# Software-pipelined row maximum on the Vector engine, reordered exp on the Scalar engine, and reworked layernorm statistics in the adjacency-attention kernel

A Trainium2 kernel in raw Bass, reviewed for correctness before it was run.

## The reference

~~~python
import numpy as np
import jax
import jax.numpy as jnp
def _softmax(x, axis=-1):
    return jax.nn.softmax(x, axis=axis)
def _gelu(x):
    return jax.nn.gelu(x, approximate=True)
def _silu(x):
    return jax.nn.silu(x)
def _sigmoid(x):
    return jax.nn.sigmoid(x)
def _layernorm(x, axis=-1, eps=1e-05):
    m = jnp.mean(x, axis=axis, keepdims=True)
    v = jnp.var(x, axis=axis, keepdims=True)
    return (x - m) / jnp.sqrt(v + eps)
def _scatter_add(tgt, idx, src, axis=0):
    return tgt.at[idx].add(src)
def _segment_sum(src, seg, n):
    return jax.ops.segment_sum(src, seg, n)
kernel_name = 'mk_adj_preln_d1_adj_r2_b2a7dd'
def setup_inputs(seed: int=0):
    np.random.seed(seed)
    _w = jnp.asarray
    def _rec_inputs():
        import jax
        import jax.numpy as jnp
        _gk = jax.random.key(seed)
        x = 7.22e-05 + 1 * jax.random.normal(jax.random.fold_in(_gk, 1), (4096, 512), jnp.float32)
        _a = jax.random.bernoulli(jax.random.fold_in(_gk, 2), 0.00195312, (4096, 4096))
        _a = jnp.logical_or(_a, jnp.swapaxes(_a, -1, -2))
        _a = jnp.logical_or(_a, jnp.eye(4096, dtype=bool))
        _af = _a.astype(jnp.float32)
        adj = _af
        return (x, adj)
    x, adj = _rec_inputs()
    def _L0_gnn_setup():
        import jax, jax.numpy as jnp
        import numpy as np
        N = 4096
        D = 512
        key = jax.random.key(seed)
        ks = jax.random.split(key, 13)
        w_scale = 1.0 / np.sqrt(D)
        inp = {'query': jax.random.normal(ks[0], (N, D), dtype=jnp.float32), 'key': jax.random.normal(ks[1], (N, D), dtype=jnp.float32), 'value': jax.random.normal(ks[2], (N, D), dtype=jnp.float32), 'adj_matrix': jax.random.randint(ks[3], (N, N), 0, 2).astype(jnp.float32), 'Wq': jax.random.normal(ks[4], (D, D), dtype=jnp.float32) * w_scale, 'bq': jax.random.normal(ks[5], (D,), dtype=jnp.float32) * 0.01, 'Wk': jax.random.normal(ks[6], (D, D), dtype=jnp.float32) * w_scale, 'bk': jax.random.normal(ks[7], (D,), dtype=jnp.float32) * 0.01, 'Wv': jax.random.normal(ks[8], (D, D), dtype=jnp.float32) * w_scale, 'bv': jax.random.normal(ks[9], (D,), dtype=jnp.float32) * 0.01, 'Wm': jax.random.normal(ks[10], (D, D), dtype=jnp.float32) * w_scale, 'bm': jax.random.normal(ks[11], (D,), dtype=jnp.float32) * 0.01}
        return inp
    _L0_gnn_all = _L0_gnn_setup()
    _L0_gnn_in = {k: v for k, v in _L0_gnn_all.items() if k in ('key', 'value', 'Wq', 'bq', 'Wk', 'bk', 'Wv', 'bv', 'Wm', 'bm')}
    del _L0_gnn_all
    return {'x': x, 'adj': adj, 'L0_gnn_key': _L0_gnn_in['key'], 'L0_gnn_value': _L0_gnn_in['value'], 'L0_gnn_Wq': _L0_gnn_in['Wq'], 'L0_gnn_bq': _L0_gnn_in['bq'], 'L0_gnn_Wk': _L0_gnn_in['Wk'], 'L0_gnn_bk': _L0_gnn_in['bk'], 'L0_gnn_Wv': _L0_gnn_in['Wv'], 'L0_gnn_bv': _L0_gnn_in['bv'], 'L0_gnn_Wm': _L0_gnn_in['Wm'], 'L0_gnn_bm': _L0_gnn_in['bm']}
def reference(x, adj, L0_gnn_key, L0_gnn_value, L0_gnn_Wq, L0_gnn_bq, L0_gnn_Wk, L0_gnn_bk, L0_gnn_Wv, L0_gnn_bv, L0_gnn_Wm, L0_gnn_bm):
    import jax
    import jax.numpy as jnp
    def _L0_gnn_ref(query, key, value, adj_matrix, Wq, bq, Wk, bk, Wv, bv, Wm, bm):
        import jax, jax.numpy as jnp
        import numpy as np
        N = 4096
        D = 512
        q = query @ Wq.T + bq
        k = key @ Wk.T + bk
        v = value @ Wv.T + bv
        scale = q.shape[0] ** 0.5
        scores = jnp.einsum('nd,md->nm', q, k) / scale
        adj_scores = scores * adj_matrix
        adj_scores = jnp.where(jnp.abs(adj_scores) < 1e-05, -1000000000.0, adj_scores)
        prob = jax.nn.softmax(adj_scores, axis=-1)
        x = jnp.einsum('nm,md->nd', prob, v)
        return x @ Wm.T + bm
    h = jnp.maximum(_layernorm(x, axis=-1), 0.0)
    x = x + _L0_gnn_ref(h, L0_gnn_key, L0_gnn_value, adj, L0_gnn_Wq, L0_gnn_bq, L0_gnn_Wk, L0_gnn_bk, L0_gnn_Wv, L0_gnn_bv, L0_gnn_Wm, L0_gnn_bm)
    return x
_drawn_inputs = setup_inputs
def setup_inputs(seed=0):
    import zlib
    import numpy as np
    out = dict(_drawn_inputs(seed))
    spreads = {}
    factors = {'L0_gnn_bq': 64.0, 'L0_gnn_bk': 64.0, 'L0_gnn_bv': 6.089, 'L0_gnn_bm': 5.69}
    for name, (base, spread) in spreads.items():
        noise = np.random.default_rng([zlib.crc32(name.encode()), seed]).standard_normal(out[name].shape)
        drawn = base * np.exp(spread * noise) if base else spread * noise
        out[name] = jnp.asarray(drawn.astype(out[name].dtype))
    for name, factor in factors.items():
        out[name] = (out[name] * factor).astype(out[name].dtype)
    return out
~~~

## The kernel before

This version passed the check below.

~~~python
import concourse.bass as bass
from concourse import mybir
from contextlib import ExitStack
def adjacency_attention(nc, x, adj, key, value, Wq, bq, Wk, bk, Wv, bv, Wm, bm, out):
    fp32 = mybir.dt.float32
    fp16 = mybir.dt.float16
    i32 = mybir.dt.int32
    ALU = mybir.AluOpType
    ACT = mybir.ActivationFunctionType
    X = mybir.AxisListType.X
    ABSMAX = bass.bass_isa.ReduceOp.absmax
    P = 128
    N, D = x.shape
    M = key.shape[0]
    ND = D // P
    CW = 512
    CM = CW // P
    NC = M // CW
    NB = N // P
    STEPS = NB * NC
    PASS = 2 * NC
    NPASS = STEPS // PASS
    LAG_T = 9
    LAG_V = 10
    NPAIR = NC // 2
    ADJ_SLOTS = 4
    EPS = 1e-5
    ROOT = float(N) ** 0.5
    TOP = 8192.0
    PSCALE = 16384.0
    EXPONENT = 0x7F800000
    assert ROOT == 64.0 and NC == 8 and N % (2 * P) == 0 and M % CW == 0 and D == 4 * P
    ctx = ExitStack()
    with ctx:
        def sb(name, shape, dt=fp32):
            return ctx.enter_context(nc.sbuf_tensor(name, shape, dt))
        def sem(name):
            return ctx.enter_context(nc.semaphore(name))
        Kbuf = sb("Kbuf", [P, NC * 2048])
        Vbuf = sb("Vbuf", [P, M // P * D])
        Zbuf = sb("Zbuf", [P, 2, NC * CW])
        adjb = sb("adjb", [P, ADJ_SLOTS, CW])
        A_sb = sb("A_sb", [P, ND, D])
        B_sb = sb("B_sb", [P, ND, D])
        xq = sb("xq", [P, D])
        ho = sb("ho", [P, ND, P])
        osb = sb("osb", [P, D])
        xr = sb("xr", [P, D])
        qT = sb("qT", [P, 2, 2, ND, P], fp16)
        pT = sb("pT", [P, 2, 2, CM, P], fp16)
        drop = sb("drop", [P, CW])
        qbias = sb("qbias", [P, D])
        obias = sb("obias", [P, D])
        ident = sb("ident", [P, P])
        bqc = sb("bqc", [P, ND])
        bkc = sb("bkc", [P, ND])
        bvc = sb("bvc", [P, ND])
        wcol = sb("wcol", [P, ND + 1])
        kmax = sb("kmax", [P, NC])
        vsum = sb("vsum", [P, NC + 2])
        kst = sb("kst", [P, 7])
        vst = sb("vst", [P, 7])
        bn = sb("bn", [P, 6])
        mv = sb("mv", [P, 2])
        rstd = sb("rstd", [P, 2])
        mhalf = sb("mhalf", [P, 1])
        qst = sb("qst", [P, 4])
        rs = sb("rs", [P, 2, 4])
        unit = sb("unit", [P, 2])
        cmx = sb("cmx", [P, 2, NC])
        smx = sb("smx", [P, 2, 3])
        psums = sb("psums", [P, 2, NPAIR])
        rsum = sb("rsum", [P, 2])
        def bank(name):
            return ctx.enter_context(nc.psum_tensor(name, [P, 512], fp32))
        S = [bank("S0"), bank("S1")]
        T = [bank("T0"), bank("T1")]
        O = [bank("O0"), bank("O1")]
        M0, M1 = bank("M0"), bank("M1")
        z0, z1 = Zbuf[:, 0, :], Zbuf[:, 1, :]
        Wq_sb = z0[:, 0:2048].rearrange("p (k d) -> p k d", k=ND)
        Wk_sb = z0[:, 2048:4096].rearrange("p (k d) -> p k d", k=ND)
        bqrep = z1[:, 0:512].rearrange("p (k n) -> p k n", k=ND)
        bvrep = z1[:, 512:1024].rearrange("p (k n) -> p k n", k=ND)
        ones = z1[:, 1024:1152]
        bmrow = z1[0:1, 1152:1664]
        VW = M // P * D - 3 * 2048
        Wv_sb = Vbuf[:, VW:VW + 2048].rearrange("p (k d) -> p k d", k=ND)
        Wm_sb = Vbuf[:, VW + 2048:VW + 4096].rearrange("p (k d) -> p k d", k=ND)
        WmT = Vbuf[:, VW + 4096:VW + 6144].rearrange("p (k d) -> p k d", k=ND)
        V_CLEAR = 4
        assert (2 + CM * V_CLEAR) * D <= VW
        START = [S[0], S[1], T[0], T[1]]
        N_WEIGHT_BANKS = 3 * ND + 3
        V_FIRST = 2
        def k_stage(g):
            at = Kbuf[:, (g + 1) * 2048:(g + 2) * 2048] if g < NC - 1 else z1[:, 2048:4096]
            return at.rearrange("p (j d) -> p j d", j=CM)
        def k_pair(g, half, s):
            at = (g * 2 + half) * ND * CW + s * CW
            return Kbuf[:, :].bitcast(fp16)[:, at:at + CW]
        V_PARTS = [(g * CM, CM) for g in range(NC - 1)] + [(M // P - 4, 2), (M // P - 2, 1), (M // P - 1, 1)]
        def v_stage(j, n=1):
            if j >= M // P - 2:
                return (xr, osb)[j - (M // P - 2)][:, :]
            return Vbuf[:, (j + 2) * D:(j + 2 + n) * D]
        def v_pair(j, half):
            at = (2 * j + half) * D
            return Vbuf[:, :].bitcast(fp16)[:, at:at + D]
        def blk(ap, s):
            return ap[:, s * P:(s + 1) * P]
        w_in = [sem(f"w_in_{n}") for n in ("qk", "v", "m")]
        b_in = sem("b_in")
        k_in = [sem(f"k_in{g}") for g in range(NC)]
        v_in = [sem(f"v_in{g}") for g in range(len(V_PARTS))]
        x_in = sem("x_in")
        x2_in = sem("x2_in")
        adj_in = [sem(f"adj_in{s}") for s in range(ADJ_SLOTS)]
        stored = sem("stored")
        ident_ready = sem("ident_ready")
        reps_ready = sem("reps_ready")
        start_mm = sem("start_mm")
        start_free = sem("start_free")
        ones_ready = sem("ones_ready")
        kmax_ready = sem("kmax_ready")
        k_small = sem("k_small")
        k_all = sem("k_all")
        k_hi = sem("k_hi")
        v_small = sem("v_small")
        v_sum = sem("v_sum")
        v_all = sem("v_all")
        v_hi = sem("v_hi")
        v_ready = sem("v_ready")
        bn_ready = sem("bn_ready")
        stats_ready = sem("stats_ready")
        var_ready = sem("var_ready")
        rstd_ready = sem("rstd_ready")
        xn_ready = sem("xn_ready")
        xT_done = sem("xT_done")
        hT_ready = sem("hT_ready")
        qp_done = sem("qp_done")
        q_small = sem("q_small")
        q_scaled = sem("q_scaled")
        qTp_done = sem("qTp_done")
        q_hi = sem("q_hi")
        q_ready = sem("q_ready")
        scores_done = sem("scores_done")
        z1_ready = sem("z1_ready")
        abs_ready = sem("abs_ready")
        drop_ready = sem("drop_ready")
        cmax_ready = sem("cmax_ready")
        rowmax_ready = sem("rowmax_ready")
        smax_ready = sem("smax_ready")
        exp_done = sem("exp_done")
        pT_done = sem("pT_done")
        p_hi = sem("p_hi")
        p_lo = sem("p_lo")
        pv_done = sem("pv_done")
        rsum_ready = sem("rsum_ready")
        osb_ready = sem("osb_ready")
        oTp_done = sem("oTp_done")
        oT_ready = sem("oT_ready")
        outp_done = sem("outp_done")
        xr_ready = sem("xr_ready")
        res_ready = sem("res_ready")
        Q_SMALL = 8
        def wait(eng, s, v):
            if not (isinstance(v, int) and v <= 0):
                eng.wait_ge(s, v)
        class Step:
            def __init__(self, i, j):
                self.t, self.j, self.c, self.p = PASS * i + j, j, j % NC, (j // NC) % 2
                self.b = 2 * i + j // NC
                fixed = isinstance(i, int)
                t, b = (self.t, self.b) if fixed else (PASS + j, 2 + j // NC)
                late = fixed and i > 0
                self.has_scores = not late or t < STEPS
                self.has_T = t >= LAG_T and (not late or t - LAG_T < STEPS)
                self.has_V = t >= LAG_V and (not late or t - LAG_V < STEPS)
                self.has_prep = not late or b + 1 < NB
                self.has_exp = b >= 1 and (not late or b - 1 < NB)
                self.has_out = b >= 2 and (not late or b - 2 < NB)
                self.more_adj = not late or t + ADJ_SLOTS < STEPS
                self.more_x = not late or b + 2 < NB
                self.pair = NPAIR * 2 * i + (j - LAG_T) // 2
                self.adj_n = (PASS // ADJ_SLOTS) * i + j // ADJ_SLOTS
        LAST = LAG_V + 5
        def run(engine, step):
            for j in range(PASS):
                step(Step(0, j))
            with engine.Fori(1, NPASS - 1) as i:
                for j in range(PASS):
                    step(Step(i, j))
            for j in range(PASS):
                step(Step(NPASS - 1, j))
            for j in range(LAST):
                step(Step(NPASS, j))
        block = ctx.enter_context(nc.Block())
        @block.sync
        def _(sp):
            def load_adj(b, c, slot):
                sp.dma_start(adjb[:, slot, :], adj[bass.ds(b * P, P), c * CW:(c + 1) * CW])\
                    .then_inc(adj_in[slot], 16)
            kv = key.rearrange("(g j p) d -> g p j d", p=P, j=CM)
            vv = value.rearrange("(j p) d -> p j d", p=P)
            sp.dma_start(Wq_sb, Wq.rearrange("(p k) d -> p k d", k=ND)).then_inc(w_in[0], 16)
            sp.dma_start(Wk_sb, Wk.rearrange("(p k) d -> p k d", k=ND)).then_inc(w_in[0], 16)
            sp.dma_start(xq[:, :], x[0:P, :]).then_inc(x_in, 16)
            for g in range(NC):
                sp.dma_start(k_stage(g), kv[g, :, :, :]).then_inc(k_in[g], 16)
            sp.dma_start(Wv_sb, Wv.rearrange("(p k) d -> p k d", k=ND)).then_inc(w_in[1], 16)
            sp.dma_start(Wm_sb, Wm.rearrange("(k p) d -> p k d", p=P)).then_inc(w_in[2], 16)
            for t in range(ADJ_SLOTS):
                load_adj(0, t, t)
            for g, (j, m) in enumerate(V_PARTS):
                if g == V_CLEAR:
                    sp.wait_ge(start_mm, N_WEIGHT_BANKS)
                sp.dma_start(v_stage(j, m).rearrange("p (j d) -> p j d", j=m), vv[:, j:j + m, :])\
                    .then_inc(v_in[g], 16)
            sp.wait_ge(qTp_done, 1)
            sp.dma_start(xq[:, :], x[P:2 * P, :]).then_inc(x_in, 16)
            def step(s):
                if s.has_scores and s.more_adj:
                    wait(sp, z1_ready, s.t + 1)
                    load_adj(s.b + (s.c + ADJ_SLOTS) // NC, (s.c + ADJ_SLOTS) % NC, s.j % ADJ_SLOTS)
                if s.c == 0 and s.has_out:
                    o = s.b - 2
                    wait(sp, stored, 16 * o)
                    sp.dma_start(xr[:, :], x[bass.ds(o * P, P), :]).then_inc(x2_in, 16)
                if s.c == 6 and s.more_x:
                    wait(sp, qTp_done, s.b + 2)
                    sp.dma_start(xq[:, :], x[bass.ds((s.b + 2) * P, P), :]).then_inc(x_in, 16)
                if s.c == 7 and s.has_out:
                    o = s.b - 2
                    wait(sp, res_ready, o + 1)
                    sp.dma_start(out[bass.ds(o * P, P), :], xr[:, :]).then_inc(stored, 16)
            run(sp, step)
            sp.wait_ge(res_ready, NB)
            sp.dma_start(out[(NB - 1) * P:NB * P, :], xr[:, :]).then_inc(stored, 16)
            sp.wait_ge(stored, 16 * NB)
        @block.gpsimd
        def _(pool):
            pool.memset(ident[:, :], 0.0).then_inc(ident_ready, 1)
            pool.memset(mhalf[:, :], -0.5)
            pool.wait_ge(ident_ready, 1)
            pool.affine_select(out=ident[:, :], in_=ident[:, :], compare_op=ALU.not_equal, fill=1.0,
                               base=0, pattern=[[-1, P]], channel_multiplier=1).then_inc(ident_ready, 1)
            def rstd_of(n):
                wait(pool, stats_ready, n)
                nc.gpsimd.tensor_scalar(rstd[:, 0:1], mv[:, 1:2], EPS, None, ALU.add).then_inc(var_ready, 1)
                wait(pool, var_ready, n)
                nc.gpsimd.tensor_tensor(rstd[:, 1:2], rstd[:, 0:1], mhalf[:, :], ALU.pow).then_inc(rstd_ready, 1)
            rstd_of(1)
            pool.wait_ge(k_small, 1)
            nc.gpsimd.partition_all_reduce(kst[:, 1:2], kst[:, 0:1], P, ABSMAX).then_inc(k_all, 1)
            pool.wait_ge(v_small, 1)
            nc.gpsimd.partition_all_reduce(vst[:, 1:2], vst[:, 0:1], P, ABSMAX).then_inc(v_all, 1)
            def step(s):
                if s.c == 0 and s.has_prep:
                    rstd_of(s.b + 2)
                if s.c == 2 and s.has_out:
                    wait(pool, x2_in, 16 * (s.b - 1))
                    nc.gpsimd.tensor_tensor(xr[:, :], xr[:, :], obias[:, :], ALU.add).then_inc(xr_ready, 1)
            run(pool, step)
        @block.tensor
        def _(pe):
            def split_product(ps, lhs, rhs, start, stop):
                nc.tensor.matmul(ps, lhs[0], rhs[0], start=start, stop=False)
                nc.tensor.matmul(ps, lhs[0], rhs[1], start=False, stop=False)
                return nc.tensor.matmul(ps, lhs[1], rhs[0], start=False, stop=stop)
            def transpose_x(n):
                wait(pe, xn_ready, n)
                wait(pe, q_ready, n - 1)
                for s in range(ND):
                    last = nc.tensor.transpose(blk(M0, s), blk(xq, s), ident[:, :])
                last.then_inc(xT_done, 1)
            def project_q(n, out_before):
                wait(pe, hT_ready, n)
                for s in range(ND):
                    nc.tensor.matmul(M0[:, 0:1], ho[:, s, :], wcol[:, s:s + 1], start=(s == 0), stop=(s == ND - 1))
                wait(pe, res_ready, out_before)
                for s in range(ND):
                    last = nc.tensor.matmul(M1[:, :], ho[:, s, :], A_sb[:, s, :], start=(s == 0), stop=(s == ND - 1))
                last.then_inc(qp_done, 1)
            def transpose_q(n):
                wait(pe, q_scaled, n)
                for s in range(ND):
                    last = nc.tensor.transpose(blk(M0, s), blk(xq, s), ident[:, :])
                last.then_inc(qTp_done, 1)
            def free(n):
                wait(pe, start_free, n - 3)
            pe.wait_ge(w_in[0], 32)
            n = 0
            for s in range(ND):
                free(n)
                for k in range(ND):
                    last = nc.tensor.matmul(START[n % 4][:, :], Wq_sb[:, k, s * P:(s + 1) * P], Wk_sb[:, k, :],
                                            start=(k == 0), stop=(k == ND - 1))
                last.then_inc(start_mm, 1)
                n += 1
            free(n)
            pe.wait_ge(reps_ready, 1)
            for k in range(ND):
                last = nc.tensor.matmul(START[n % 4][:, :], bqrep[:, k, :], Wk_sb[:, k, :], start=(k == 0), stop=(k == ND - 1))
            last.then_inc(start_mm, 1)
            n += 1
            free(n)
            for s in range(ND + 1):
                for k in range(ND):
                    lhs = Wq_sb[:, k, s * P:(s + 1) * P] if s < ND else bqrep[:, k, :]
                    last = nc.tensor.matmul(START[n % 4][:, s:s + 1], lhs, bkc[:, k:k + 1], start=(k == 0), stop=(k == ND - 1))
            last.then_inc(start_mm, 1)
            n += 1
            pe.wait_ge(ident_ready, 2)
            transpose_x(1)
            pe.wait_ge(start_free, ND + 2)
            project_q(1, 0)
            pe.wait_ge(w_in[2], 16)
            wmv = Wm_sb.rearrange("f s (e k) -> f s k e", k=ND)
            for k in range(ND):
                free(n)
                for s in range(ND):
                    last = nc.tensor.transpose(blk(START[n % 4], s), wmv[:, s, k, :], ident[:, :])
                last.then_inc(start_mm, 1)
                n += 1
            pe.wait_ge(w_in[1], 16)
            for s in range(ND):
                free(n)
                if s == 0:
                    pe.wait_ge(start_free, n)
                for k in range(ND):
                    last = nc.tensor.matmul(START[n % 4][:, :], Wv_sb[:, k, s * P:(s + 1) * P], WmT[:, k, :],
                                            start=(k == 0), stop=(k == ND - 1))
                last.then_inc(start_mm, 1)
                n += 1
            free(n)
            for k in range(ND):
                nc.tensor.matmul(START[n % 4][:, :], bvrep[:, k, :], WmT[:, k, :], start=(k == 0), stop=False)
            nc.tensor.matmul(START[n % 4][:, :], ones[0:1, :], bmrow, start=False, stop=True).then_inc(start_mm, 1)
            n += 1
            assert n == N_WEIGHT_BANKS
            for g in range(NC):
                pe.wait_ge(k_in[g], 16)
                for s in range(ND):
                    free(n)
                    for m in range(CM):
                        last = nc.tensor.transpose(blk(START[n % 4], m), k_stage(g)[:, m, s * P:(s + 1) * P], ident[:, :])
                    last.then_inc(start_mm, 1)
                    n += 1
            transpose_q(1)
            pe.wait_ge(start_free, n)
            def step(s):
                if s.has_scores:
                    if s.c == 0:
                        wait(pe, q_ready, s.b + 1)
                    wait(pe, z1_ready, s.t - 1)
                    for f in range(ND):
                        last = split_product(S[s.j % 2][:, :], [qT[:, s.p, h, f, :] for h in range(2)],
                                             [k_pair(s.c, h, f) for h in range(2)], f == 0, f == ND - 1)
                    last.then_inc(scores_done, 1)
                if s.has_T:
                    ju = s.j - LAG_T
                    if ju % 2 == 0:
                        wait(pe, exp_done, s.pair + 1)
                    wait(pe, p_lo, s.t - LAG_T - 1)
                    probs = Zbuf[:, (ju // NC) % 2, (ju % NC) * CW:(ju % NC + 1) * CW]
                    for m in range(CM):
                        last = nc.tensor.transpose(blk(T[ju % 2], m), blk(probs, m), ident[:, :])
                    last.then_inc(pT_done, 1)
                if s.has_V:
                    jw = s.j - LAG_V
                    wait(pe, p_lo, s.t - LAG_V + 1)
                    if jw % NC == 0:
                        wait(pe, osb_ready, s.b - 2)
                    if isinstance(s.t, int) and s.t < PASS:
                        wait(pe, v_ready, (jw + 1) * CM if s.t < PASS - 1 else M // P)
                    for m in range(CM):
                        tile = (jw % NC) * CM + m
                        last = split_product(O[(jw // NC) % 2][:, :], [pT[:, jw % 2, h, m, :] for h in range(2)],
                                             [v_pair(tile, h) for h in range(2)],
                                             jw % NC == 0 and m == 0, jw % NC == NC - 1 and m == CM - 1)
                    last.then_inc(pv_done, 1)
                if s.c == 2 and s.has_prep:
                    transpose_x(s.b + 2)
                if s.c == 3 and s.has_prep:
                    project_q(s.b + 2, s.b - 2)
                if s.c == 4 and s.has_out:
                    o = s.b - 2
                    wait(pe, osb_ready, o + 1)
                    if s.has_prep:
                        wait(pe, q_small, Q_SMALL * (s.b + 1) + 1)
                    wait(pe, res_ready, o)
                    for f in range(ND):
                        last = nc.tensor.transpose(blk(M1, f), blk(osb, f), ident[:, :])
                    last.then_inc(oTp_done, 1)
                if s.c == 5 and s.has_prep:
                    transpose_q(s.b + 2)
                if s.c == 6 and s.has_out:
                    wait(pe, oT_ready, s.b - 1)
                    for f in range(ND):
                        last = nc.tensor.matmul(M1[:, :], ho[:, f, :], B_sb[:, f, :], start=(f == 0), stop=(f == ND - 1))
                    last.then_inc(outp_done, 1)
            run(pe, step)
        @block.scalar
        def _(act):
            act.dma_start(bqc[:, :], bq.rearrange("(p k) -> p k", k=ND)).then_inc(b_in, 16)
            act.dma_start(bkc[:, :], bk.rearrange("(p k) -> p k", k=ND)).then_inc(b_in, 16)
            act.dma_start(bvc[:, :], bv.rearrange("(p k) -> p k", k=ND)).then_inc(b_in, 16)
            act.dma_start(bmrow, bm.rearrange("(a n) -> a n", a=1)).then_inc(b_in, 16)
            def h_T(n, out_before):
                wait(act, xT_done, n)
                wait(act, outp_done, out_before)
                nc.scalar.activation(ho[:, :, :].rearrange("p s n -> p (s n)"), M0[:, :], ACT.Relu).then_inc(hT_ready, 1)
            def q_high(n, p):
                wait(act, qTp_done, n)
                nc.scalar.activation(qT[:, p, 0, :, :].rearrange("p s n -> p (s n)"), M0[:, :], ACT.Copy).then_inc(q_hi, 1)
            n = 0
            def out_of(dst, width=512, scale=1.0):
                nonlocal n
                act.wait_ge(start_mm, n + 1)
                nc.scalar.activation(dst, START[n % 4][:, 0:width], ACT.Copy, scale=scale).then_inc(start_free, 1)
                n += 1
            for s in range(ND):
                out_of(A_sb[:, s, :])
            out_of(qbias[:, :])
            out_of(wcol[:, :], ND + 1, 1.0 / ROOT)
            h_T(1, 0)
            for k in range(ND):
                out_of(WmT[:, k, :])
            for s in range(ND):
                out_of(B_sb[:, s, :])
            out_of(obias[:, :])
            act.wait_ge(k_small, 5)
            for g in range(NC):
                for s in range(ND):
                    act.wait_ge(start_mm, n + 1)
                    nc.scalar.activation(k_pair(g, 0, s), START[n % 4][:, :], ACT.Copy,
                                         scale=kst[:, 4:5]).then_inc(k_hi, 1)
                    n += 1
            q_high(1, 0)
            for g, (j, m) in enumerate(V_PARTS):
                act.wait_ge(v_in[g], 16)
                if g > 0:
                    act.wait_ge(v_sum, g)
                scrap = pT[:, :, :, :, :].rearrange("p a b m n -> p (a b m n)")[:, 0:m * D]
                nc.scalar.activation(scrap, v_stage(j, m), ACT.Abs, scale=2.0 ** -14,
                                     accum_out=vsum[:, g:g + 1]).then_inc(v_sum, 1)
            def value_high(j):
                if j == 0:
                    act.wait_ge(v_small, 5)
                if j >= 2:
                    act.wait_ge(v_ready, j - 1)
                nc.scalar.activation(v_pair(j, 0), v_stage(j), ACT.Copy, scale=vst[:, 4:5]).then_inc(v_hi, 1)
            def step(s):
                if s.c % 2 == 0 and s.has_exp:
                    k, pp = s.c // 2, 1 - s.p
                    if k == 0:
                        wait(act, smax_ready, 2 * s.b)
                    at = Zbuf[:, pp, 2 * k * CW:2 * (k + 1) * CW]
                    nc.scalar.activation(at, at, ACT.Exp, bias=smx[:, pp, 1:2], scale=smx[:, pp, 2:3],
                                         accum_out=psums[:, pp, k:k + 1]).then_inc(exp_done, 1)
                if s.has_T:
                    ju = s.j - LAG_T
                    wait(act, pT_done, s.t - LAG_T + 1)
                    wait(act, pv_done, s.t - LAG_T - 1)
                    nc.scalar.activation(pT[:, ju % 2, 0, :, :].rearrange("p m n -> p (m n)"), T[ju % 2][:, :],
                                         ACT.Copy, scale=PSCALE).then_inc(p_hi, 1)
                if s.has_scores:
                    wait(act, z1_ready, s.t + 1)
                    wait(act, cmax_ready, s.t)
                    nc.scalar.activation(drop[:, :], Zbuf[:, s.p, s.c * CW:(s.c + 1) * CW], ACT.Abs).then_inc(abs_ready, 1)
                if isinstance(s.t, int) and V_FIRST <= s.t < V_FIRST + NC:
                    for j in range((s.t - V_FIRST) * CM, (s.t - V_FIRST + 1) * CM):
                        value_high(j)
                if s.c == 2 and s.has_prep:
                    h_T(s.b + 2, s.b - 2)
                if s.c == 4 and s.has_out:
                    wait(act, oTp_done, s.b - 1)
                    if s.has_prep:
                        wait(act, qp_done, s.b + 2)
                    nc.scalar.activation(ho[:, :, :].rearrange("p s n -> p (s n)"), M1[:, :], ACT.Copy).then_inc(oT_ready, 1)
                if s.c == 5 and s.has_prep:
                    q_high(s.b + 2, 1 - s.p)
            run(act, step)
        @block.vector
        def _(dve):
            def stats(n):
                wait(dve, x_in, 16 * n)
                nc.vector.bn_stats(bn[:, :], xq[:, :]).then_inc(bn_ready, 1)
                wait(dve, bn_ready, n)
                nc.vector.bn_aggr(mv[:, :], bn[:, :]).then_inc(stats_ready, 1)
            def normalise(n):
                wait(dve, rstd_ready, n)
                nc.vector.tensor_scalar(xq[:, :], xq[:, :], mv[:, 0:1], rstd[:, 1:2], ALU.subtract, ALU.mult)\
                    .then_inc(xn_ready, 1)
            def row_scales(n, p):
                first = Q_SMALL * (n - 1)
                wait(dve, qp_done, n)
                nc.vector.tensor_tensor(xq[:, :], M1[:, :], qbias[:, :], ALU.add).then_inc(q_small, 1)
                wait(dve, q_small, first + 1)
                nc.vector.tensor_reduce(qst[:, 0:1], xq[:, :], X, ALU.max, apply_absolute_value=True).then_inc(q_small, 1)
                wait(dve, q_small, first + 2)
                nc.vector.tensor_scalar_max(qst[:, 1:2], qst[:, 0:1], 2.0 ** -20).then_inc(q_small, 1)
                wait(dve, q_small, first + 3)
                nc.vector.tensor_scalar(qst[:, 2:3].bitcast(i32), qst[:, 1:2].bitcast(i32), EXPONENT, None,
                                        ALU.bitwise_and).then_inc(q_small, 1)
                wait(dve, q_small, first + 4)
                nc.vector.reciprocal(qst[:, 3:4], qst[:, 2:3]).then_inc(q_small, 1)
                nc.vector.tensor_scalar(unit[:, p:p + 1], qst[:, 2:3], kunit, None, ALU.mult).then_inc(q_small, 1)
                wait(dve, q_small, first + 5)
                nc.vector.tensor_scalar(rs[:, p, 0:1], qst[:, 3:4], kper, None, ALU.mult).then_inc(q_small, 1)
                wait(dve, q_small, first + 7)
                nc.vector.tensor_scalar(rs[:, p, 3:4], M0[:, 0:1], wcol[:, ND:ND + 1], rs[:, p, 0:1], ALU.add, ALU.mult)
                nc.vector.tensor_scalar(rs[:, p, 1:2], rs[:, p, 0:1], 1e-5, None, ALU.mult)
                nc.vector.tensor_scalar(rs[:, p, 2:3], rs[:, p, 0:1], -1e9, None, ALU.mult).then_inc(q_small, 1)
                nc.vector.tensor_scalar(xq[:, :], xq[:, :], qst[:, 3:4], TOP, ALU.mult, ALU.mult).then_inc(q_scaled, 1)
            def q_low(n, p):
                wait(dve, q_hi, n)
                nc.vector.tensor_tensor(qT[:, p, 1, :, :].rearrange("p s n -> p (s n)"), M0[:, :],
                                        qT[:, p, 0, :, :].rearrange("p s n -> p (s n)"), ALU.subtract).then_inc(q_ready, 1)
            kscale, kunit, kper = kst[:, 4:5], kst[:, 5:6], kst[:, 6:7]
            vscale, vunit = vst[:, 4:5], vst[:, 5:6]
            dve.wait_ge(b_in, 64)
            nc.vector.memset(ones, 1.0).then_inc(ones_ready, 1)
            dve.wait_ge(ones_ready, 1)
            for k in range(ND):
                nc.vector.tensor_scalar(bqrep[:, k, :], ones, bqc[:, k:k + 1], None, ALU.mult)
                last = nc.vector.tensor_scalar(bvrep[:, k, :], ones, bvc[:, k:k + 1], None, ALU.mult)
            last.then_inc(reps_ready, 1)
            stats(1)
            normalise(1)
            def scale_of(st, chain, reduced, least, top, unit_of):
                dve.wait_ge(reduced, 1)
                nc.vector.tensor_scalar_max(st[:, 0:1], st[:, 1:2], least).then_inc(chain, 1)
                dve.wait_ge(chain, 2)
                nc.vector.tensor_scalar(st[:, 2:3].bitcast(i32), st[:, 0:1].bitcast(i32), EXPONENT, None,
                                        ALU.bitwise_and).then_inc(chain, 1)
                dve.wait_ge(chain, 3)
                nc.vector.reciprocal(st[:, 3:4], st[:, 2:3]).then_inc(chain, 1)
                nc.vector.tensor_scalar(st[:, 5:6], st[:, 2:3], unit_of, None, ALU.mult)
                dve.wait_ge(chain, 4)
                nc.vector.tensor_scalar(st[:, 4:5], st[:, 3:4], top, None, ALU.mult)
                nc.vector.tensor_scalar(st[:, 6:7], st[:, 3:4], 1.0 / unit_of, None, ALU.mult).then_inc(chain, 1)
            for g in range(NC):
                dve.wait_ge(k_in[g], 16)
                last = nc.vector.tensor_reduce(kmax[:, g:g + 1], k_stage(g).rearrange("p j d -> p (j d)"), X, ALU.max,
                                               apply_absolute_value=True)
            last.then_inc(kmax_ready, 1)
            dve.wait_ge(kmax_ready, 1)
            nc.vector.tensor_reduce(kst[:, 0:1], kmax[:, :], X, ALU.max).then_inc(k_small, 1)
            scale_of(kst, k_small, k_all, 2.0 ** -40, TOP, 1.0 / (TOP * TOP * ROOT))
            dve.wait_ge(k_small, 5)
            row_scales(1, 0)
            n = N_WEIGHT_BANKS
            for g in range(NC):
                for s in range(ND):
                    dve.wait_ge(k_hi, g * ND + s + 1)
                    nc.vector.scalar_tensor_tensor(out=k_pair(g, 1, s), in0=START[n % 4][:, :], scalar=kscale,
                                                   in1=k_pair(g, 0, s), op0=ALU.mult, op1=ALU.subtract)\
                        .then_inc(start_free, 1)
                    n += 1
            q_low(1, 0)
            def value_low(j):
                dve.wait_ge(v_hi, j + 1)
                nc.vector.scalar_tensor_tensor(out=v_pair(j, 1), in0=v_stage(j), scalar=vscale,
                                               in1=v_pair(j, 0), op0=ALU.mult, op1=ALU.subtract).then_inc(v_ready, 1)
            def step(s):
                z = Zbuf[:, s.p, s.c * CW:(s.c + 1) * CW]
                if s.has_scores:
                    r = s.p
                    if s.c == 0:
                        wait(dve, q_small, Q_SMALL * (s.b + 1))
                    wait(dve, scores_done, s.t + 1)
                    wait(dve, adj_in[s.j % ADJ_SLOTS], 16 * (s.adj_n + 1))
                    wait(dve, pT_done, s.t - PASS + 1)
                    nc.vector.scalar_tensor_tensor(out=z, in0=S[s.j % 2][:, :], scalar=rs[:, r, 3:4],
                                                   in1=adjb[:, s.j % ADJ_SLOTS, :], op0=ALU.add, op1=ALU.mult)\
                        .then_inc(z1_ready, 1)
                if s.has_T:
                    ju = s.j - LAG_T
                    wait(dve, p_hi, s.t - LAG_T + 1)
                    nc.vector.scalar_tensor_tensor(out=pT[:, ju % 2, 1, :, :].rearrange("p m n -> p (m n)"),
                                                   in0=T[ju % 2][:, :], scalar=PSCALE,
                                                   in1=pT[:, ju % 2, 0, :, :].rearrange("p m n -> p (m n)"),
                                                   op0=ALU.mult, op1=ALU.subtract).then_inc(p_lo, 1)
                if s.has_scores:
                    wait(dve, abs_ready, s.t + 1)
                    nc.vector.tensor_scalar(drop[:, :], drop[:, :], rs[:, r, 1:2], rs[:, r, 2:3], ALU.is_lt, ALU.mult)\
                        .then_inc(drop_ready, 1)
                    wait(dve, drop_ready, s.t + 1)
                    nc.vector.tensor_tensor_reduce(out=z, in0=drop[:, :], in1=z, scale=1.0, scalar=-3.4e38,
                                                   op0=ALU.add, op1=ALU.max, accum_out=cmx[:, r, s.c:s.c + 1])\
                        .then_inc(cmax_ready, 1)
                    if s.c == NC - 1:
                        wait(dve, cmax_ready, s.t + 1)
                        nc.vector.tensor_reduce(smx[:, r, 0:1], cmx[:, r, :], X, ALU.max).then_inc(rowmax_ready, 1)
                        wait(dve, exp_done, NPAIR * (s.b - 1))
                        nc.vector.tensor_copy(smx[:, r, 2:3], unit[:, r:r + 1]).then_inc(smax_ready, 1)
                        wait(dve, rowmax_ready, s.b + 1)
                        nc.vector.tensor_scalar(smx[:, r, 1:2], smx[:, r, 0:1], unit[:, r:r + 1], -1.0,
                                                ALU.mult, ALU.mult).then_inc(smax_ready, 1)
                if isinstance(s.t, int):
                    if s.t == V_FIRST - 1:
                        dve.wait_ge(v_sum, len(V_PARTS))
                        nc.vector.tensor_reduce(vst[:, 0:1], vsum[:, :], X, ALU.add).then_inc(v_small, 1)
                        scale_of(vst, v_small, v_all, 2.0 ** -40, 1.0, 1.0 / PSCALE)
                    if V_FIRST <= s.t < V_FIRST + NC:
                        for j in range((s.t - V_FIRST) * CM, (s.t - V_FIRST + 1) * CM):
                            value_low(j)
                if s.c == 0 and s.has_prep:
                    stats(s.b + 2)
                if s.c == 1 and s.has_prep:
                    normalise(s.b + 2)
                if s.c == 1 and s.has_out:
                    o, q = s.b - 2, s.p
                    wait(dve, exp_done, NPAIR * (o + 1))
                    nc.vector.tensor_reduce(rsum[:, 0:1], psums[:, q, :], X, ALU.add).then_inc(rsum_ready, 1)
                    wait(dve, rsum_ready, 2 * o + 1)
                    nc.vector.reciprocal(rsum[:, 1:2], rsum[:, 0:1]).then_inc(rsum_ready, 1)
                    wait(dve, rsum_ready, 2 * o + 2)
                    wait(dve, pv_done, NC * (o + 1))
                    wait(dve, oTp_done, o)
                    nc.vector.tensor_scalar(osb[:, :], O[q][:, :], rsum[:, 1:2], vunit, ALU.mult, ALU.mult)\
                        .then_inc(osb_ready, 1)
                if s.c == 3 and s.has_prep:
                    row_scales(s.b + 2, 1 - s.p)
                if s.c == 5 and s.has_prep:
                    q_low(s.b + 2, 1 - s.p)
                if s.c == 6 and s.has_out:
                    wait(dve, outp_done, s.b - 1)
                    wait(dve, xr_ready, s.b - 1)
                    nc.vector.tensor_tensor(xr[:, :], M1[:, :], xr[:, :], ALU.add).then_inc(res_ready, 1)
            run(dve, step)
_INS = ["x", "adj", "L0_gnn_key", "L0_gnn_value", "L0_gnn_Wq", "L0_gnn_bq", "L0_gnn_Wk", "L0_gnn_bk",
        "L0_gnn_Wv", "L0_gnn_bv", "L0_gnn_Wm", "L0_gnn_bm"]
_OUTS = [((4096, 512), "float32")]
def kernel(**inputs):
    import numpy as _np
    import concourse.bacc as _bacc
    from concourse import mybir as _mybir
    from concourse.bass_utils import run_bass_kernel_spmd as _run
    nc = _bacc.Bacc("TRN2", target_bir_lowering=False, num_devices=1)
    arrays, args = {}, []
    for name in _INS:
        a = _np.ascontiguousarray(inputs[name])
        arrays[f"in_{name}_dram"] = a
        args.append(nc.dram_tensor(f"in_{name}_dram", a.shape, _mybir.dt.from_np(a.dtype), kind="ExternalInput").ap())
    for i, (shape, dtype) in enumerate(_OUTS):
        dt = _mybir.dt.from_np(_np.dtype(dtype))
        args.append(nc.dram_tensor(f"out_{i}_dram", shape, dt, kind="ExternalOutput").ap())
    adjacency_attention(nc, *args)
    r = _run(nc, [arrays], core_ids=[0])
    return r.results[0]["out_0_dram"]
~~~

## The change

The change takes same-engine completion waits off the Vector engine's critical path. The masked-maximum pass of chunk t-1 now runs in step t, behind the score-times-adjacency product of chunk t. The `bn_stats`/`bn_aggr` pair is split around that product so its latency is covered too. The Scalar engine issues the Abs that feeds the drop mask before the Exp of the previous block, and GpSimd adds epsilon through a `tensor_tensor` with a constant column instead of a `tensor_scalar`.

~~~diff
--- before.py
+++ after.py
@@ -63,8 +63,9 @@
         bn = sb("bn", [P, 6])
         mv = sb("mv", [P, 2])
         rstd = sb("rstd", [P, 2])
         mhalf = sb("mhalf", [P, 1])
+        eps = sb("eps", [P, 1])
         qst = sb("qst", [P, 4])
         rs = sb("rs", [P, 2, 4])
         unit = sb("unit", [P, 2])
         cmx = sb("cmx", [P, 2, NC])
@@ -174,8 +175,9 @@
                 fixed = isinstance(i, int)
                 t, b = (self.t, self.b) if fixed else (PASS + j, 2 + j // NC)
                 late = fixed and i > 0
                 self.has_scores = not late or t < STEPS
+                self.has_max = t >= 1 and (not late or t - 1 < STEPS)
                 self.has_T = t >= LAG_T and (not late or t - LAG_T < STEPS)
                 self.has_V = t >= LAG_V and (not late or t - LAG_V < STEPS)
                 self.has_prep = not late or b + 1 < NB
                 self.has_exp = b >= 1 and (not late or b - 1 < NB)
@@ -241,14 +243,15 @@
         @block.gpsimd
         def _(pool):
             pool.memset(ident[:, :], 0.0).then_inc(ident_ready, 1)
             pool.memset(mhalf[:, :], -0.5)
+            pool.memset(eps[:, :], EPS)
             pool.wait_ge(ident_ready, 1)
             pool.affine_select(out=ident[:, :], in_=ident[:, :], compare_op=ALU.not_equal, fill=1.0,
                                base=0, pattern=[[-1, P]], channel_multiplier=1).then_inc(ident_ready, 1)
             def rstd_of(n):
                 wait(pool, stats_ready, n)
-                nc.gpsimd.tensor_scalar(rstd[:, 0:1], mv[:, 1:2], EPS, None, ALU.add).then_inc(var_ready, 1)
+                nc.gpsimd.tensor_tensor(rstd[:, 0:1], mv[:, 1:2], eps[:, :], ALU.add).then_inc(var_ready, 1)
                 wait(pool, var_ready, n)
                 nc.gpsimd.tensor_tensor(rstd[:, 1:2], rstd[:, 0:1], mhalf[:, :], ALU.pow).then_inc(rstd_ready, 1)
             rstd_of(1)
             pool.wait_ge(k_small, 1)
@@ -451,15 +454,8 @@
                 if j >= 2:
                     act.wait_ge(v_ready, j - 1)
                 nc.scalar.activation(v_pair(j, 0), v_stage(j), ACT.Copy, scale=vst[:, 4:5]).then_inc(v_hi, 1)
             def step(s):
-                if s.c % 2 == 0 and s.has_exp:
-                    k, pp = s.c // 2, 1 - s.p
-                    if k == 0:
-                        wait(act, smax_ready, 2 * s.b)
-                    at = Zbuf[:, pp, 2 * k * CW:2 * (k + 1) * CW]
-                    nc.scalar.activation(at, at, ACT.Exp, bias=smx[:, pp, 1:2], scale=smx[:, pp, 2:3],
-                                         accum_out=psums[:, pp, k:k + 1]).then_inc(exp_done, 1)
                 if s.has_T:
                     ju = s.j - LAG_T
                     wait(act, pT_done, s.t - LAG_T + 1)
                     wait(act, pv_done, s.t - LAG_T - 1)
@@ -468,8 +464,15 @@
                 if s.has_scores:
                     wait(act, z1_ready, s.t + 1)
                     wait(act, cmax_ready, s.t)
                     nc.scalar.activation(drop[:, :], Zbuf[:, s.p, s.c * CW:(s.c + 1) * CW], ACT.Abs).then_inc(abs_ready, 1)
+                if s.c % 2 == 0 and s.has_exp:
+                    k, pp = s.c // 2, 1 - s.p
+                    if k == 0:
+                        wait(act, smax_ready, 2 * s.b)
+                    at = Zbuf[:, pp, 2 * k * CW:2 * (k + 1) * CW]
+                    nc.scalar.activation(at, at, ACT.Exp, bias=smx[:, pp, 1:2], scale=smx[:, pp, 2:3],
+                                         accum_out=psums[:, pp, k:k + 1]).then_inc(exp_done, 1)
                 if isinstance(s.t, int) and V_FIRST <= s.t < V_FIRST + NC:
                     for j in range((s.t - V_FIRST) * CM, (s.t - V_FIRST + 1) * CM):
                         value_high(j)
                 if s.c == 2 and s.has_prep:
@@ -483,12 +486,12 @@
                     q_high(s.b + 2, 1 - s.p)
             run(act, step)
         @block.vector
         def _(dve):
-            def stats(n):
+            def row_stats(n):
                 wait(dve, x_in, 16 * n)
                 nc.vector.bn_stats(bn[:, :], xq[:, :]).then_inc(bn_ready, 1)
-                wait(dve, bn_ready, n)
+            def mean_var():
                 nc.vector.bn_aggr(mv[:, :], bn[:, :]).then_inc(stats_ready, 1)
             def normalise(n):
                 wait(dve, rstd_ready, n)
                 nc.vector.tensor_scalar(xq[:, :], xq[:, :], mv[:, 0:1], rstd[:, 1:2], ALU.subtract, ALU.mult)\
@@ -526,9 +529,11 @@
             for k in range(ND):
                 nc.vector.tensor_scalar(bqrep[:, k, :], ones, bqc[:, k:k + 1], None, ALU.mult)
                 last = nc.vector.tensor_scalar(bvrep[:, k, :], ones, bvc[:, k:k + 1], None, ALU.mult)
             last.then_inc(reps_ready, 1)
-            stats(1)
+            row_stats(1)
+            dve.wait_ge(bn_ready, 1)
+            mean_var()
             normalise(1)
             def scale_of(st, chain, reduced, least, top, unit_of):
                 dve.wait_ge(reduced, 1)
                 nc.vector.tensor_scalar_max(st[:, 0:1], st[:, 1:2], least).then_inc(chain, 1)
@@ -564,19 +569,42 @@
                 dve.wait_ge(v_hi, j + 1)
                 nc.vector.scalar_tensor_tensor(out=v_pair(j, 1), in0=v_stage(j), scalar=vscale,
                                                in1=v_pair(j, 0), op0=ALU.mult, op1=ALU.subtract).then_inc(v_ready, 1)
             def step(s):
-                z = Zbuf[:, s.p, s.c * CW:(s.c + 1) * CW]
+                r = s.p
+                z = Zbuf[:, r, s.c * CW:(s.c + 1) * CW]
+                if s.c == 0 and s.has_prep:
+                    row_stats(s.b + 2)
                 if s.has_scores:
-                    r = s.p
                     if s.c == 0:
                         wait(dve, q_small, Q_SMALL * (s.b + 1))
+                        if s.has_prep:
+                            wait(dve, bn_ready, s.b + 2)
                     wait(dve, scores_done, s.t + 1)
                     wait(dve, adj_in[s.j % ADJ_SLOTS], 16 * (s.adj_n + 1))
                     wait(dve, pT_done, s.t - PASS + 1)
+                    wait(dve, drop_ready, s.t)
                     nc.vector.scalar_tensor_tensor(out=z, in0=S[s.j % 2][:, :], scalar=rs[:, r, 3:4],
                                                    in1=adjb[:, s.j % ADJ_SLOTS, :], op0=ALU.add, op1=ALU.mult)\
                         .then_inc(z1_ready, 1)
+                if s.c == 0 and s.has_prep:
+                    mean_var()
+                if s.has_max:
+                    if not s.has_scores:
+                        wait(dve, drop_ready, s.t)
+                    q, c = (s.j - 1) // NC % 2, (s.j - 1) % NC
+                    last = Zbuf[:, q, c * CW:(c + 1) * CW]
+                    nc.vector.tensor_tensor_reduce(out=last, in0=drop[:, :], in1=last, scale=1.0, scalar=-3.4e38,
+                                                   op0=ALU.add, op1=ALU.max, accum_out=cmx[:, q, c:c + 1])\
+                        .then_inc(cmax_ready, 1)
+                    if s.c == 0:
+                        wait(dve, cmax_ready, s.t)
+                        nc.vector.tensor_reduce(smx[:, q, 0:1], cmx[:, q, :], X, ALU.max).then_inc(rowmax_ready, 1)
+                        wait(dve, exp_done, NPAIR * (s.b - 2))
+                        nc.vector.tensor_copy(smx[:, q, 2:3], unit[:, q:q + 1]).then_inc(smax_ready, 1)
+                        wait(dve, rowmax_ready, s.b)
+                        nc.vector.tensor_scalar(smx[:, q, 1:2], smx[:, q, 0:1], unit[:, q:q + 1], -1.0,
+                                                ALU.mult, ALU.mult).then_inc(smax_ready, 1)
                 if s.has_T:
                     ju = s.j - LAG_T
                     wait(dve, p_hi, s.t - LAG_T + 1)
                     nc.vector.scalar_tensor_tensor(out=pT[:, ju % 2, 1, :, :].rearrange("p m n -> p (m n)"),
@@ -586,30 +614,16 @@
                 if s.has_scores:
                     wait(dve, abs_ready, s.t + 1)
                     nc.vector.tensor_scalar(drop[:, :], drop[:, :], rs[:, r, 1:2], rs[:, r, 2:3], ALU.is_lt, ALU.mult)\
                         .then_inc(drop_ready, 1)
-                    wait(dve, drop_ready, s.t + 1)
-                    nc.vector.tensor_tensor_reduce(out=z, in0=drop[:, :], in1=z, scale=1.0, scalar=-3.4e38,
-                                                   op0=ALU.add, op1=ALU.max, accum_out=cmx[:, r, s.c:s.c + 1])\
-                        .then_inc(cmax_ready, 1)
-                    if s.c == NC - 1:
-                        wait(dve, cmax_ready, s.t + 1)
-                        nc.vector.tensor_reduce(smx[:, r, 0:1], cmx[:, r, :], X, ALU.max).then_inc(rowmax_ready, 1)
-                        wait(dve, exp_done, NPAIR * (s.b - 1))
-                        nc.vector.tensor_copy(smx[:, r, 2:3], unit[:, r:r + 1]).then_inc(smax_ready, 1)
-                        wait(dve, rowmax_ready, s.b + 1)
-                        nc.vector.tensor_scalar(smx[:, r, 1:2], smx[:, r, 0:1], unit[:, r:r + 1], -1.0,
-                                                ALU.mult, ALU.mult).then_inc(smax_ready, 1)
                 if isinstance(s.t, int):
                     if s.t == V_FIRST - 1:
                         dve.wait_ge(v_sum, len(V_PARTS))
                         nc.vector.tensor_reduce(vst[:, 0:1], vsum[:, :], X, ALU.add).then_inc(v_small, 1)
                         scale_of(vst, v_small, v_all, 2.0 ** -40, 1.0, 1.0 / PSCALE)
                     if V_FIRST <= s.t < V_FIRST + NC:
                         for j in range((s.t - V_FIRST) * CM, (s.t - V_FIRST + 1) * CM):
                             value_low(j)
-                if s.c == 0 and s.has_prep:
-                    stats(s.b + 2)
                 if s.c == 1 and s.has_prep:
                     normalise(s.b + 2)
                 if s.c == 1 and s.has_out:
                     o, q = s.b - 2, s.p
~~~

## The check

The check is the build for the chip, then a run in the instruction-level simulator with its race detector on. The run must end, and the outputs must be finite and agree with the reference within bounds. The ways it can end:

A. it passes
B. a data race: two accesses to the same memory (SBUF, PSUM or DRAM) that nothing orders, a PSUM bank conflict among them
C. a semaphore race: a wait that different increments can meet, or an increment or clear that is not ordered with a wait and can change what the wait sees
D. deadlock or hang: instructions wait on each other for ever, whether the build finds the cycle, the simulator stops, or the run times out
E. NaN or inf turns up in an output or on the way
F. wrong values: finite, but they differ from the reference by more than the check allows
G. a read of memory that was never written or still holds another tile's data, or an access out of bounds
H. the build refuses the kernel: no space, an operand or instruction that the hardware rules do not allow, or a check of the builder such as low-precision accumulation
I. the chip stops the program with an error

## The review, before the run

The constants are NC=8, PASS=16, STEPS=256 and NB=32.

**Delayed maximum.**
- `has_max` covers t=1..256, so 256 maxima match 256 score chunks. The last one falls in the tail, under `if not s.has_scores: wait(dve, drop_ready, s.t)`, at 256.
- Indices: j=0 gives q=1, c=7, and j=8 gives q=0, c=7. Both are right.
- `drop`: the maximum of t-1 reads it after `wait(dve, drop_ready, s.t)`. ACT overwrites it only after `wait(act, cmax_ready, s.t)`. DVE masks it after `abs_ready` t+1. This is closed.
- The Z chunk of t-1: the product reaches Abs through `z1_ready`, then DVE through `abs_ready`. The in-place maximum is therefore ordered after both.

**Row maximum and exp.**
- At c=0 of block b, the finished block is b-1. The waits `cmax_ready` 8b, `rowmax_ready` b and `exp_done` 4(b-2) all match.
- ACT waits for `smax_ready` 2b, and DVE raises it in step 8b before its own wait on `abs_ready`. Moving Exp behind Abs therefore closes no cycle.
- `unit[q]` is rewritten at step 8b+3. Abs of 8b+1 follows the Exp that waited for `smax_ready`, and DVE waits for that Abs, so the rewrite is ordered.
- `psums` and `smx` keep two parities with matching `exp_done` waits.

**Progress.**
- PE transposes at 8b+1 need the Exp issued by ACT in step 8b. That Exp needs only products and maxima up to step 8b.
- `row_stats(b+2)` now blocks at the start of step 8b on an x load that SP issues at 8b-2. That load needs `z1_ready` 8b-1 and `qTp_done` b+1, both from earlier steps.
- For b=0 the load follows the prelude's `qTp_done` 1. At t=1 the value-scale all-reduce precedes GpSimd's `rstd_of(2)`, and DVE asks for them in the same order.

**Statistics.** `has_prep` implies `has_scores`, so `wait(dve, bn_ready, s.b + 2)` always precedes `mean_var()`. The prelude has its own wait. `mv` and `bn` are reused only after `rstd_ready` has come back.

**PSUM, space, numerics.** Bank users and their guards are unchanged. `eps` adds 4 bytes per partition to about 207 KiB, by my sum under the usable 208. The arithmetic is the same.

**Least trusted: `eps` on GpSimd.** `pool.memset(eps[:, :], EPS)` carries no increment.
- The next wait, `pool.wait_ge(ident_ready, 1)`, is met by the earlier memset of `ident`, so it says nothing about `eps`.
- `affine_select` raises `ident_ready` to 2, but GpSimd never waits for 2.
- `rstd_of(1)` waits only for `stats_ready` 1. DVE raises that after `b_in`, `ones_ready`, `x_in` and `bn_ready`. None of these depends on GpSimd.
- Then `nc.gpsimd.tensor_tensor(rstd[:, 0:1], mv[:, 1:2], eps[:, :], ALU.add)` reads `eps`. Only program order lies between the write and this read.

The neighbouring `mhalf` looks the same but is not. Its reader comes after `wait(pool, var_ready, n)`, raised by a later GpSimd instruction, so in-order completion covers the memset. The old code used EPS as an immediate and had no such read. Later calls of `rstd_of` are covered; only the first is exposed.

Whether this is reported depends on the detector treating same-engine program order as no order. The passing version suggests that it does:
- it waits on `ident_ready` between a GpSimd memset and `affine_select`;
- it waits on `var_ready` inside `rstd_of`;
- it waits on `ones_ready` after a DVE memset;
- it waits on `v_sum` merely to let ACT overwrite a scrap area.

No same-engine dependence there was found resting on program order alone. The Trainium skill's GPSIMD Engine Reference says consecutive Pool instructions are no barrier between cores. Here the partitions match core for core, so silicon would probably give the right value, but a happens-before check would still object.

Chances: A 0.30, B 0.60, C 0.02, D 0.03, E 0.01, F 0.01, G 0.01, H 0.02, I 0.00.

Forecast: B.

## The result

The version failed with a data race.

~~~text
RaceCondition: Single-core race (core 0)
READ(eps) without proper synchronization with prior op WRITE(eps) which is Pool instruction #7, but this READ is only synchronized with Pool instructions through #5.
Prior Instruction I-358 :  PL Memset out=[dt.float32@eps_set:[[1, 128], [1, 1]]] mode=Const constant=925353388 
Current Instruction I-364 :  PL TensorTensor wait:S[stats_ready]>=1 out=[dt.float32@rstd_set:[[2, 128], [1, 1]]] in=[dt.float32@mv_set+1:[[2, 128], [1, 1]], dt.float32@eps_set:[[1, 128], [1, 1]]] op=AluOpType.add  update:S[var_ready]++1
~~~

## The repair

A later version passed the same check. Against the failing version:

~~~diff
--- before.py
+++ after.py
@@ -242,9 +242,9 @@
             sp.wait_ge(stored, 16 * NB)
         @block.gpsimd
         def _(pool):
-            pool.memset(ident[:, :], 0.0).then_inc(ident_ready, 1)
             pool.memset(mhalf[:, :], -0.5)
             pool.memset(eps[:, :], EPS)
+            pool.memset(ident[:, :], 0.0).then_inc(ident_ready, 1)
             pool.wait_ge(ident_ready, 1)
             pool.affine_select(out=ident[:, :], in_=ident[:, :], compare_op=ALU.not_equal, fill=1.0,
                                base=0, pattern=[[-1, P]], channel_multiplier=1).then_inc(ident_ready, 1)
~~~

## Why

**The fault.** `pool.memset(eps[:, :], EPS)` writes a new column with no increment of its own. The first reader is `nc.gpsimd.tensor_tensor(rstd[:, 0:1], mv[:, 1:2], eps[:, :], ALU.add)` inside `rstd_of(1)`. Both run on the same engine, and no semaphore wait lies between them that covers the write.

**The order of events.** In code order GpSimd issues the memset of `ident` (with `ident_ready`), the memset of `mhalf` and the memset of `eps`. It then issues `pool.wait_ge(ident_ready, 1)`, the `affine_select`, and `rstd_of(1)`.

The wait for `ident_ready` at 1 is met by the first of the three memsets. The tool calls the write of `eps` "Pool instruction #7" and says the read is synchronized "through #5". Counting back from #7 over the three adjacent memsets gives `mhalf` as #6 and `ident` as #5. So the last Pool instruction the read is known to follow is the memset that carries the increment, two places before the write of `eps`.

The `affine_select` raises `ident_ready` to 2, but GpSimd never waits for 2. The read waits only for `stats_ready` at 1. The Vector engine raises that after `b_in`, `ones_ready`, `x_in` and `bn_ready`. None of these comes from GpSimd, so they carry no knowledge of its memsets.

The message fits in its details. The Memset constant 925353388 is 0x3727C5AC, the fp32 pattern of 1e-5. The reading instruction carries `wait:S[stats_ready]>=1` and `update:S[var_ready]++1`.

**Why `mhalf` was not reported.** It has no increment either. Its reader follows `wait(pool, var_ready, n)`, and `var_ready` is raised by a Pool instruction later than the memset. The earlier version passed with `EPS` as an immediate, so it had no column to order. From the second call of `rstd_of` on, `eps` is covered as well, because the `var_ready` wait of the first call lies in between.

**The repair.** One line moves: the memset of `ident`, with its `.then_inc(ident_ready, 1)`, now comes after the other two. The increment that `pool.wait_ge(ident_ready, 1)` waits for now belongs to the last of the three, so the wait covers the write of `eps` as well. Counts and targets of `ident_ready` are unchanged. PE's `pe.wait_ge(ident_ready, 2)` and the ordering before `affine_select` hold as before.

This is a cure. The write is ordered before the read by a real wait, given that a Pool instruction's completion implies that earlier ones are complete. The chip pages support that: each Q7 core works in strict FIFO order, and an instruction completes only when all eight cores are done. `mhalf` gains the same cover but did not need it.

**The rest of the change.** The repair leaves the delayed maximum, the moved Exp and the split statistics untouched, and that version passed. They did not cause the failure, and this check finds nothing further in them.

An increment on the memset of `eps` with its own wait should serve too (not run). The evidence does not settle whether the failing version's values would have been right, since the detector stopped it first.

## On a chip

Probably only the checker objects: the Trainium skill's GPSIMD Engine Reference reports stale reads where a Pool instruction reads partitions that a different core wrote in the preceding one. Here, by the code, each core reads the partitions it wrote itself, with an `affine_select` and a wait for `stats_ready` in between. No chip run is shown, and a stale `eps` could spoil the layernorm of the first 128 rows.

## The review in hindsight

The review named the cause and chose the right letter. The step that decided it was to ask which increment meets the wait: `pool.wait_ge(ident_ready, 1)`, "is met by the earlier memset of `ident`, so it says nothing about `eps`". It then followed `stats_ready` back through the Vector engine and found nothing there that depends on GpSimd. That is what the tool's "through #5" against "#7" says. The contrast with `mhalf` and the remark that only the first call is exposed also agree with the code.

The open question was whether the detector counts program order on one engine as order. The review judged this from the waits in the version that passed, which was sound evidence. One sentence there is too broad: "No same-engine dependence there was found resting on program order alone." The matmuls in `split_product` accumulate into one PSUM bank in program order with no wait between them. The inference holds for the GpSimd, Vector and Scalar waits it lists.

## What to carry to other kernels

When an immediate is replaced by a constant column, the column becomes a write that each reader must be ordered after, even a reader on the same engine. Find the wait before the first read and ask which instruction's increment meets it: if that is a compute instruction, the wait can vouch for it and for compute instructions its engine issued earlier, but by itself for nothing issued later. In a group of setup writes by compute instructions of one engine, check that the increment that is waited for sits on the last one. A neighbouring constant that passes may be covered by a later wait that the new one lacks.
